# Earlier switch to two alternating PSUM banks for the hidden-activation transposes in the expert phase

A Trainium2 kernel in raw Bass, reviewed for correctness before it was run.

## The reference

~~~python
import numpy as np
import jax
import jax.numpy as jnp
def _softmax(x, axis=-1):
    return jax.nn.softmax(x, axis=axis)
def _gelu(x):
    return jax.nn.gelu(x, approximate=True)
def _silu(x):
    return jax.nn.silu(x)
def _sigmoid(x):
    return jax.nn.sigmoid(x)
def _layernorm(x, axis=-1, eps=1e-05):
    m = jnp.mean(x, axis=axis, keepdims=True)
    v = jnp.var(x, axis=axis, keepdims=True)
    return (x - m) / jnp.sqrt(v + eps)
def _scatter_add(tgt, idx, src, axis=0):
    return tgt.at[idx].add(src)
def _segment_sum(src, seg, n):
    return jax.ops.segment_sum(src, seg, n)
kernel_name = 'mk_decoder_postln_d1_seqx_r8_faa8b7'
def setup_inputs(seed: int=0):
    np.random.seed(seed)
    _w = jnp.asarray
    def _rec_inputs():
        import jax
        import jax.numpy as jnp
        _rk = jax.random.key(seed)
        x = -0.0002928 + 1 * jax.random.normal(jax.random.fold_in(_rk, 1), (8, 256, 128), jnp.float32)
        _lenS = 256 - jax.random.randint(jax.random.fold_in(_rk, 7), (8,), 0, max(1, 256 // 4) + 1, jnp.int32)
        _lenS2 = 256 - jax.random.randint(jax.random.fold_in(_rk, 8), (8,), 0, max(1, 256 // 4) + 1, jnp.int32)
        _ctx_1024P = jax.random.normal(jax.random.fold_in(_rk, 11), (8, 16, 128), jnp.float32)
        _ctx_1024c = jax.random.dirichlet(jax.random.fold_in(_rk, 511), 0.3 * jnp.ones((16,), jnp.float32), (8, 256))
        _ctx_1024t = jnp.einsum('bsk,bkd->bsd', _ctx_1024c, _ctx_1024P)
        _ctx_1024t = _ctx_1024t * jax.lax.rsqrt(jnp.mean(jnp.square(_ctx_1024t)) + 1e-12) * 0.953939
        ctx_1024 = -1.39393e-06 + 0.999914 * (_ctx_1024t + 0.3 * jax.random.normal(jax.random.fold_in(_rk, 611), (8, 256, 128), jnp.float32))
        return (x, ctx_1024)
    x, ctx_1024 = _rec_inputs()
    def _L0_attn_setup():
        import jax, jax.numpy as jnp
        import numpy as np
        DIM = 128
        D_STATE = 32
        HEADDIM = 64
        EXPAND = 2
        CHUNK = 64
        D_INNER = EXPAND * DIM
        NHEADS = D_INNER // HEADDIM
        ROPE_DIM = int(0.5 * D_STATE)
        D_IN_PROJ = 2 * D_INNER + 2 * D_STATE + NHEADS
        B_SZ = 4
        L = 512
        def _segsum(a):
            T = a.shape[-1]
            cs = jnp.cumsum(a, axis=-1)
            d = cs[..., :, None] - cs[..., None, :]
            mask = jnp.tril(jnp.ones((T, T), bool))
            return jnp.where(mask, d, -jnp.inf)
        def _rope(v):
            t = jnp.arange(v.shape[1], dtype=jnp.float32)
            inv_freq = 1.0 / 10000.0 ** (jnp.arange(0, ROPE_DIM, 2, dtype=jnp.float32) / ROPE_DIM)
            ang = t[:, None] * inv_freq[None, :]
            cos, sin = (jnp.cos(ang)[None], jnp.sin(ang)[None])
            vr, vp = (v[..., :ROPE_DIM], v[..., ROPE_DIM:])
            v1, v2 = (vr[..., 0::2], vr[..., 1::2])
            r = jnp.stack([v1 * cos - v2 * sin, v1 * sin + v2 * cos], axis=-1)
            return jnp.concatenate([r.reshape(vr.shape), vp], axis=-1)
        key = jax.random.key(seed)
        ks = jax.random.split(key, 8)
        return {'x': jax.random.normal(ks[0], (B_SZ, L, DIM), jnp.float32), 'ln_w': jnp.ones((DIM,), jnp.float32), 'ln_b': jnp.zeros((DIM,), jnp.float32), 'W_in': jax.random.normal(ks[1], (DIM, D_IN_PROJ), jnp.float32) * 0.02, 'dt_bias': jax.random.uniform(ks[2], (NHEADS,), jnp.float32, -4.0, -1.0), 'A_log': jnp.log(jax.random.uniform(ks[3], (NHEADS,), jnp.float32, 1.0, 16.0)), 'D': jax.random.normal(ks[4], (NHEADS,), jnp.float32) * 0.1 + 1.0, 'rms_w': jnp.ones((D_INNER,), jnp.float32), 'W_out': jax.random.normal(ks[5], (D_INNER, DIM), jnp.float32) * 0.02}
    _L0_attn_all = _L0_attn_setup()
    _L0_attn_in = {k: v for k, v in _L0_attn_all.items() if k in ('ln_w', 'ln_b', 'W_in', 'dt_bias', 'A_log', 'D', 'rms_w', 'W_out')}
    del _L0_attn_all
    def _L0_xattn_setup():
        import jax, jax.numpy as jnp
        import numpy as np
        D_MODEL = 128
        NUM_HEAD = 16
        key = jax.random.key(seed)
        ks = jax.random.split(key, 11)
        B, S, D = (2, 256, D_MODEL)
        s = 0.02
        return {'Q': jax.random.normal(ks[0], (B, S, D), jnp.float32), 'K': jax.random.normal(ks[1], (B, S, D), jnp.float32), 'V': jax.random.normal(ks[2], (B, S, D), jnp.float32), 'Wq': jax.random.normal(ks[3], (D, D), jnp.float32) * s, 'bq': jnp.zeros((D,), jnp.float32), 'Wk': jax.random.normal(ks[4], (D, D), jnp.float32) * s, 'bk': jnp.zeros((D,), jnp.float32), 'Wv': jax.random.normal(ks[5], (D, D), jnp.float32) * s, 'bv': jnp.zeros((D,), jnp.float32), 'Wo': jax.random.normal(ks[6], (D, D), jnp.float32) * s, 'bo': jnp.zeros((D,), jnp.float32)}
    _L0_xattn_all = _L0_xattn_setup()
    _L0_xattn_in = {k: v for k, v in _L0_xattn_all.items() if k in ('Wq', 'bq', 'Wk', 'bk', 'Wv', 'bv', 'Wo', 'bo')}
    del _L0_xattn_all
    def _L0_ffn_setup():
        import jax, jax.numpy as jnp
        import numpy as np
        E = 8
        TOPK = 2
        D = 128
        F = 512
        B, S = (2, 64)
        def _gmm(x, W, expert_onehot):
            return jnp.einsum('te,td,edf->tf', expert_onehot, x, W)
        key = jax.random.key(seed)
        k1, k2, k3, k4, k5 = jax.random.split(key, 5)
        scale_d = 1.0 / np.sqrt(D)
        scale_f = 1.0 / np.sqrt(F)
        return {'inputs': jax.random.normal(k1, (B, S, D), jnp.float32), 'gate_kernel': jax.random.normal(k2, (D, E), jnp.float32) * scale_d, 'w0': jax.random.normal(k3, (E, D, F), jnp.float32) * scale_d, 'w1': jax.random.normal(k4, (E, D, F), jnp.float32) * scale_d, 'wo': jax.random.normal(k5, (E, F, D), jnp.float32) * scale_f}
    _L0_ffn_all = _L0_ffn_setup()
    _L0_ffn_in = {k: v for k, v in _L0_ffn_all.items() if k in ('gate_kernel', 'w0', 'w1', 'wo')}
    del _L0_ffn_all
    return {'x': x, 'ctx_1024': ctx_1024, 'L0_attn_ln_w': _L0_attn_in['ln_w'], 'L0_attn_ln_b': _L0_attn_in['ln_b'], 'L0_attn_W_in': _L0_attn_in['W_in'], 'L0_attn_dt_bias': _L0_attn_in['dt_bias'], 'L0_attn_A_log': _L0_attn_in['A_log'], 'L0_attn_D': _L0_attn_in['D'], 'L0_attn_rms_w': _L0_attn_in['rms_w'], 'L0_attn_W_out': _L0_attn_in['W_out'], 'L0_xattn_Wq': _L0_xattn_in['Wq'], 'L0_xattn_bq': _L0_xattn_in['bq'], 'L0_xattn_Wk': _L0_xattn_in['Wk'], 'L0_xattn_bk': _L0_xattn_in['bk'], 'L0_xattn_Wv': _L0_xattn_in['Wv'], 'L0_xattn_bv': _L0_xattn_in['bv'], 'L0_xattn_Wo': _L0_xattn_in['Wo'], 'L0_xattn_bo': _L0_xattn_in['bo'], 'L0_ffn_gate_kernel': _L0_ffn_in['gate_kernel'], 'L0_ffn_w0': _L0_ffn_in['w0'], 'L0_ffn_w1': _L0_ffn_in['w1'], 'L0_ffn_wo': _L0_ffn_in['wo']}
def reference(x, ctx_1024, L0_attn_ln_w, L0_attn_ln_b, L0_attn_W_in, L0_attn_dt_bias, L0_attn_A_log, L0_attn_D, L0_attn_rms_w, L0_attn_W_out, L0_xattn_Wq, L0_xattn_bq, L0_xattn_Wk, L0_xattn_bk, L0_xattn_Wv, L0_xattn_bv, L0_xattn_Wo, L0_xattn_bo, L0_ffn_gate_kernel, L0_ffn_w0, L0_ffn_w1, L0_ffn_wo):
    import jax
    import jax.numpy as jnp
    def _L0_attn_ref(x, ln_w, ln_b, W_in, dt_bias, A_log, D, rms_w, W_out):
        import jax, jax.numpy as jnp
        import numpy as np
        DIM = 128
        D_STATE = 32
        HEADDIM = 64
        EXPAND = 2
        CHUNK = 64
        D_INNER = EXPAND * DIM
        NHEADS = D_INNER // HEADDIM
        ROPE_DIM = int(0.5 * D_STATE)
        D_IN_PROJ = 2 * D_INNER + 2 * D_STATE + NHEADS
        B_SZ = 4
        L = 512
        def _segsum(a):
            T = a.shape[-1]
            cs = jnp.cumsum(a, axis=-1)
            d = cs[..., :, None] - cs[..., None, :]
            mask = jnp.tril(jnp.ones((T, T), bool))
            return jnp.where(mask, d, -jnp.inf)
        def _rope(v):
            t = jnp.arange(v.shape[1], dtype=jnp.float32)
            inv_freq = 1.0 / 10000.0 ** (jnp.arange(0, ROPE_DIM, 2, dtype=jnp.float32) / ROPE_DIM)
            ang = t[:, None] * inv_freq[None, :]
            cos, sin = (jnp.cos(ang)[None], jnp.sin(ang)[None])
            vr, vp = (v[..., :ROPE_DIM], v[..., ROPE_DIM:])
            v1, v2 = (vr[..., 0::2], vr[..., 1::2])
            r = jnp.stack([v1 * cos - v2 * sin, v1 * sin + v2 * cos], axis=-1)
            return jnp.concatenate([r.reshape(vr.shape), vp], axis=-1)
        B, Ls, _ = x.shape
        mu = jnp.mean(x, -1, keepdims=True)
        var = jnp.var(x, -1, keepdims=True)
        h = (x - mu) * jax.lax.rsqrt(var + 1e-06) * ln_w + ln_b
        zxbcdt = h @ W_in
        z = zxbcdt[..., :D_INNER]
        xs = jax.nn.silu(zxbcdt[..., D_INNER:2 * D_INNER])
        Bc = jax.nn.silu(zxbcdt[..., 2 * D_INNER:2 * D_INNER + D_STATE])
        Cc = jax.nn.silu(zxbcdt[..., 2 * D_INNER + D_STATE:2 * D_INNER + 2 * D_STATE])
        dt = jax.nn.softplus(zxbcdt[..., -NHEADS:] + dt_bias)
        Bc, Cc = (_rope(Bc), _rope(Cc))
        A = -jnp.exp(A_log)
        xh = xs.reshape(B, Ls, NHEADS, HEADDIM)
        nc = Ls // CHUNK
        Xc = (xh * dt[..., None]).reshape(B, nc, CHUNK, NHEADS, HEADDIM)
        a = (dt * A).reshape(B, nc, CHUNK, NHEADS).transpose(0, 3, 1, 2)
        Bk = Bc.reshape(B, nc, CHUNK, D_STATE)
        Ck = Cc.reshape(B, nc, CHUNK, D_STATE)
        A_cs = jnp.cumsum(a, axis=-1)
        Lmat = jnp.exp(_segsum(a))
        scores = jnp.einsum('bcln,bcsn->bcls', Ck, Bk)
        M = scores[:, None] * Lmat
        Yd = jnp.einsum('bhcls,bcshp->bclhp', M, Xc)
        decay_states = jnp.exp(A_cs[..., -1:] - A_cs)
        states = jnp.einsum('bcln,bhcl,bclhp->bchpn', Bk, decay_states, Xc)
        states = jnp.concatenate([jnp.zeros_like(states[:, :1]), states], axis=1)
        dc = jnp.exp(_segsum(jnp.pad(A_cs[..., -1], ((0, 0), (0, 0), (1, 0)))))
        states_in = jnp.einsum('bhzc,bchpn->bzhpn', dc, states)[:, :-1]
        Yo = jnp.einsum('bcln,bchpn,bhcl->bclhp', Ck, states_in, jnp.exp(A_cs))
        y = (Yd + Yo).reshape(B, Ls, NHEADS, HEADDIM) + xh * D[None, None, :, None]
        y = y.reshape(B, Ls, D_INNER)
        y = y * jax.nn.silu(z)
        y = y * jax.lax.rsqrt(jnp.mean(y * y, -1, keepdims=True) + 1e-06) * rms_w
        return x + y @ W_out
    def _L0_xattn_ref(Q, K, V, Wq, bq, Wk, bk, Wv, bv, Wo, bo):
        import jax, jax.numpy as jnp
        import numpy as np
        D_MODEL = 128
        NUM_HEAD = 16
        b, s, d = Q.shape
        h = NUM_HEAD
        hd = d // h
        q = (Q @ Wq.T + bq).reshape(b, s, h, hd)
        k = (K @ Wk.T + bk).reshape(b, s, h, hd)
        v = (V @ Wv.T + bv).reshape(b, s, h, hd)
        atten = jnp.einsum('bqhd,bkhd->bhqk', q, k) / jnp.sqrt(jnp.float32(hd))
        atten = jax.nn.softmax(atten, axis=3)
        out = jnp.einsum('bhqk,bkhv->bqhv', atten, v).reshape(b, s, d)
        return out @ Wo.T + bo
    def _L0_ffn_ref(inputs, gate_kernel, w0, w1, wo):
        import jax, jax.numpy as jnp
        import numpy as np
        E = 8
        TOPK = 2
        D = 128
        F = 512
        B, S = (2, 64)
        def _gmm(x, W, expert_onehot):
            return jnp.einsum('te,td,edf->tf', expert_onehot, x, W)
        dtype = inputs.dtype
        gate_logits = jnp.einsum('bsd,de->bse', inputs, gate_kernel)
        weights, selected_experts = jax.lax.top_k(gate_logits, TOPK)
        weights = jax.nn.softmax(weights.astype(jnp.float32), axis=-1).astype(dtype)
        inputs_2d = jnp.reshape(inputs, (-1, D))
        flat_sel = jnp.ravel(selected_experts)
        sort_idx = jnp.argsort(flat_sel)
        rep = jnp.repeat(inputs_2d, TOPK, axis=0)
        sorted_hidden = jnp.take(rep, sort_idx, axis=0)
        T = flat_sel.shape[0]
        group_sizes = jnp.zeros((E,), jnp.int32).at[flat_sel].add(1)
        expert_ids = jnp.repeat(jnp.arange(E), group_sizes, total_repeat_length=T)
        onehot = jax.nn.one_hot(expert_ids, E, dtype=dtype)
        layer_1 = _gmm(sorted_hidden, w0, onehot)
        layer_2 = _gmm(sorted_hidden, w1, onehot)
        intermediate = jax.nn.silu(layer_1) * layer_2
        layer_3 = _gmm(intermediate, wo, onehot)
        unsort = jnp.take(layer_3, jnp.argsort(sort_idx), axis=0)
        combined = unsort * jnp.ravel(weights)[:, None]
        out = jnp.sum(combined.reshape(-1, TOPK, D), axis=1)
        return out.reshape(inputs.shape).astype(dtype)
    x = _layernorm(x + _L0_attn_ref(x, L0_attn_ln_w, L0_attn_ln_b, L0_attn_W_in, L0_attn_dt_bias, L0_attn_A_log, L0_attn_D, L0_attn_rms_w, L0_attn_W_out), axis=-1)
    x = _layernorm(x + _L0_xattn_ref(x, ctx_1024, ctx_1024, L0_xattn_Wq, L0_xattn_bq, L0_xattn_Wk, L0_xattn_bk, L0_xattn_Wv, L0_xattn_bv, L0_xattn_Wo, L0_xattn_bo), axis=-1)
    x = _layernorm(x + _L0_ffn_ref(x, L0_ffn_gate_kernel, L0_ffn_w0, L0_ffn_w1, L0_ffn_wo), axis=-1)
    return x
_drawn_inputs = setup_inputs
def setup_inputs(seed=0):
    import zlib
    import numpy as np
    out = dict(_drawn_inputs(seed))
    spreads = {'L0_attn_ln_w': (1.0, 0.2),
     'L0_attn_ln_b': (0.0, 0.1),
     'L0_attn_rms_w': (1.0, 0.2),
     'L0_xattn_bq': (0.0, 0.8),
     'L0_xattn_bk': (0.0, 0.8),
     'L0_xattn_bv': (0.0, 0.1),
     'L0_xattn_bo': (0.0, 0.1)}
    factors = {'L0_attn_dt_bias': 4.858, 'L0_attn_A_log': 8.0, 'L0_xattn_Wq': 8.0, 'L0_xattn_Wk': 6.169}
    for name, (base, spread) in spreads.items():
        noise = np.random.default_rng([zlib.crc32(name.encode()), seed]).standard_normal(out[name].shape)
        drawn = base * np.exp(spread * noise) if base else spread * noise
        out[name] = jnp.asarray(drawn.astype(out[name].dtype))
    for name, factor in factors.items():
        out[name] = (out[name] * factor).astype(out[name].dtype)
    return out
~~~

## The kernel before

This version passed the check below.

Parts that the change does not touch are left out, as marked.

~~~python
from contextlib import ExitStack
import itertools
import numpy as np
import concourse.bass as bass
from concourse import mybir
F32 = mybir.dt.float32
F32R = mybir.dt.float32r
I32 = mybir.dt.int32
U32 = mybir.dt.uint32
BF16 = mybir.dt.bfloat16
ACT = mybir.ActivationFunctionType
ALU = mybir.AluOpType
AX_X = mybir.AxisListType.X
P = 128
B = 8
S = 256
D = 128
NT = B * S // P
TPS = S // P
DI = 256
NS = 32
NH = 4
HP = DI // NH
ROPE = NS // 2
DZ = 2 * DI + 2 * NS
DIN = DZ + NH
AH = 16
HD = D // AH
GJ = 4
GR = AH // GJ
RING = 4
NP = 4
PAIRS_B = AH // 2
NPAIR = PAIRS_B * B
LEAD = 13
NE = 8
FF = 512
FC = FF // P
BANK = 512
TOPK = 2
T = B * S
SLOT_TILES = TOPK * T // P + NE - 1
LT = T // P
PAIRS = T * TOPK
FULL_BATCHES = (5, 7)
FULL_TILES = [-(-(b * S * TOPK - NE * (P - 1)) // P) for b in FULL_BATCHES]
LAST_PART = len(FULL_BATCHES)
PART_BATCHES = (*FULL_BATCHES, B)
TILE_GROUPS = [slice(t, u) for t, u in zip([0, *FULL_TILES], [*FULL_TILES, SLOT_TILES])]
ROW, ROW_CODE, ROW_WEIGHT = D + 2, D, D + 1
EXPERT_ROWS = T + P
SLOT_ROWS = P + NE * EXPERT_ROWS
W_HEAD, W_REST, W_OUT, W_ALL = 0, 2 * FF, 4 * FF, 6 * FF
W_RING = NT * D // FF
PIECES = 3 * NE
XG, AHEAD = 8, 4
XT, TURNED_AHEAD, DOWN_LAG, HS = 3, 2, 3, 3
SCALE = 1.0 / float(np.sqrt(np.float32(HD)))
LEADS_IN = 33
FIRST_TILES, FIRST_PACE, PACE = 7, 3, 4
GROUP = 4
TURNED_SUMS = 2
END_TILES = (0, 5, 10, 14, 16)
LAGS = (('load_queries', 12), ('query', 11), ('turn_x1', 10), ('mix_norm', 9), ('mix_residual', 7), ('mix_project', 7), ('turn_mixed', 6))
TILE_LAGS = (('mix_square', 5), ('mix', 3), ('mix_matrix', 0), ('mix_exps', -1), ('scale_inputs', -5), ('mask_decays', -3), ('load_sums', -10))
FIRST_STEP = -LEADS_IN - 10
SPLIT_LAG, ROWS_LAG = 0, 3
COLUMN_HALVES = (slice(0, P // 2), slice(P // 2, P))
# ... lines 69 to 76 left out
Y_RING = 6
# ... lines 78 to 92 left out
class Bank:
    def __init__(self, queue):
        self.queue, self.sem, self.value = queue, None, 0
    def freed_at(self, sem, value):
        self.sem, self.value = sem, value
    def wait(self):
        if self.sem is not None:
            self.queue.wait_ge(self.sem, self.value)
def tile_step(t):
    return FIRST_PACE * min(t, FIRST_TILES) + PACE * max(t - FIRST_TILES, 0) - LEADS_IN
def mixer_step(n):
    for stage, lag in LAGS:
# ... lines 105 to 112 left out
                yield stage, t
def after_attention(n):
    for (stage, lag), sooner in zip(AFTER, SOONER):
        for b in range(B):
            if n == PAIRS_B * (b + 1) + 1 + (sooner if b >= SOON_FROM else lag):
                yield from stage(b)
def whole(name):
    return lambda b: ((name, b),)
def half(name, part):
    return lambda b: ((name, b, part),)
AFTER = (
    (lambda b: (("rank_chosen", b), ("place_chosen", b)), 13),
    (lambda b: (("gate_top", b), ("choose", b)), 9),
    (whole("split_x2"), 8),
    (whole("x2_norm"), 7),
    (whole("out_project"), 6),
    (whole("turn_heads"), 5),
    (half("divide", 1), 3),
    (half("divide", 0), 2),
    (half("evacuate", 1), 0),
)
SOONER = (10, 9, 7, 6, 5, 4, 3, 2, 0)
SOON_FROM = B - 2
CHOSEN_BY_POOL = B - 1
COUNTED = PAIRS_B * FULL_BATCHES[0] + 1 + 13
END_HALVES = {
    0: (("silu_table",), ("weigh", NPAIR // 2 - 1, 0), ("split_x2", B - 2)),
    1: (("weigh", NPAIR // 2 - 1, 1), ("evacuate", B - 1, 1)),
    2: (("gate_top", B - 2), ("choose", B - 2)),
    4: (("divide", B - 1, 0),),
    5: (("rank_chosen", B - 2), ("place_chosen", B - 2)),
    6: (("divide", B - 1, 1),),
    7: (("count_tiles", 1),),
    8: (("turn_heads", B - 1),),
    9: (("rank_tiles", 1),),
    10: (("out_project", B - 1),),
    11: (("place_tiles", 1),),
    12: (("x2_norm", B - 1),),
    14: (("split_x2", B - 1),),
    16: (("gate_top", B - 1), ("choose", B - 1)),
    18: (("rank_chosen", B - 1), ("place_chosen", B - 1)),
    20: (("count_tiles", 2),),
    21: (("rank_tiles", 2),),
    22: (("place_tiles", 2),),
}
LAST_MIXER = tile_step(NT - 1) + LAGS[0][1]
def front_order():
    yield "norm_inputs", 0
    for i in range(NT + 1):
        if i < NT:
            yield "turn_normed", i
        if i >= 1:
            yield "project", i - 1
        if i % 2 == 1:
            yield "turn_context", i // 2
        elif i >= 2:
            yield "keys_values", i // 2 - 1
            yield "rotate", i // 2 - 1
        if i in (0, 2, 4):
            yield "norm_inputs", i // 2 + 1
    yield "softplus",
    for g in range(NT // GROUP):
        yield "turn_bc", g
    yield "score_tiles",
    yield "sums",
def expert_halves():
    for i in range(SLOT_TILES + DOWN_LAG):
        first, second = [], []
        if i + AHEAD < SLOT_TILES:
            first.append(("load_tile", i + AHEAD))
        if i < SLOT_TILES:
            first.append(("up", i))
        if i >= DOWN_LAG:
            second.append(("down", i - DOWN_LAG))
        if i + TURNED_AHEAD < SLOT_TILES:
            second.append(("turn_x2", i + TURNED_AHEAD))
        if 1 <= i <= SLOT_TILES:
            second.append(("turn_hidden", i - 1))
        yield first
        yield second
def tiles_step(n):
    for stage, lag in (("count_tiles", 1), ("rank_tiles", 2), ("place_tiles", 3)):
        if n == COUNTED + lag:
            yield stage, 0
    if n == NPAIR - 4:
        for i in range(AHEAD):
            yield "load_tile", i
    if n == NPAIR - 2:
        for i in range(TURNED_AHEAD):
            yield "turn_x2", i
        yield "expert_of", 0
def middle_order():
    piece = 0
    for n in range(FIRST_STEP, NPAIR):
        quad, odd = divmod(n, 2)
        exps = n if 0 <= n < NPAIR else None
        maxima = n + LEAD if 0 <= n + LEAD < NPAIR else None
        if exps is not None or maxima is not None:
            yield "scores", exps, maxima
# ... lines 212 to 235 left out
    for h, half_tile in enumerate(expert_halves()):
        yield from END_HALVES.get(h, ())
        yield from half_tile
HALF_SET, ZO_SET, E_SET, ZEROS_SET, VALS_ONES, ROUTE_CONSTS, W_OUT_SET = 1, 3, 4, 5, 6, 10, 12
ONE_SET, SP_IN, DT_READY, A_READY, AV_ZERO = 1, 2, 3, 4, 5
SP_EXP, SP_LN, NEG_A_EXP, CS_SET, DEC_SET = 1, 2, 3, 4, 7
SUMS_MM, CS_T = 1, 2
USED, SELECTED, ADDRESSED = 6, 7, 8
RANKED, ADDRESSES = 5, 6
SIGNALS = (
# ... lines 246 to 250 left out
    "r2 ln2_var ln2_in ln2 x2 x2_t x2T rows_x2 gate_mm logit ge topped chosen compared rank_mm counted w_hi w_lo "
    "xg_t xT_hi xT_lo up_mm sil hid turn_mm hsT_hi hsT_lo down_mm y_half y_add "
    "end_var end_in end_scaled end_ln out_act out_dve"
).split()
ARRIVALS = (
# ... lines 256 to 259 left out
def build(nc, A, out):
    ctx = ExitStack()
    with ctx:
        def sb(name, shape, dt=F32):
            return ctx.enter_context(nc.sbuf_tensor(name, shape, dt))
        psum = ctx.enter_context(nc.psum_tensor("banks", [P, 8, BANK], F32))
        def bank(n, k=1):
            return psum[:, n, :] if k == 1 else psum[:, n:n + k, :].rearrange("p k n -> p (k n)")
        s = {name: ctx.enter_context(nc.semaphore(f"s_{name}")) for name in SIGNALS}
        a = {name: ctx.enter_context(nc.semaphore(f"a_{name}")) for name in ARRIVALS}
        TE, V, C, G = nc.tensor, nc.vector, nc.scalar, nc.gpsimd
        EXPS, MAXIMA, AV, MISC, Y_SUMS, MIX = bank(0, 2), bank(2, 2), bank(4), bank(5), bank(6), bank(7)
# ... lines 272 to 326 left out
        def msb(name, shape, dt=F32):
            return mixer.enter_context(nc.sbuf_tensor(name, shape, dt))
# ... lines 329 to 366 left out
        q_dram = nc.dram_tensor("q_dram", [B, P, NP, S], F32, kind="Internal").ap()
        k_dram = nc.dram_tensor("k_dram", [B, P, NP, S], F32, kind="Internal").ap()
        y_dram = nc.dram_tensor("y_dram", [PAIRS + Y_RING * P, D], F32, kind="Internal").ap()
        slots_dram = nc.dram_tensor("slots_dram", [SLOT_ROWS, ROW], F32, kind="Internal").ap()
        cs_dram = nc.dram_tensor("cs_dram", [NT * NH, P], F32, kind="Internal").ap()
# ... lines 372 to 375 left out
        work = ctx_in[:, :, :].rearrange("p t d -> p (t d)")
        decay = work[:, 0:3 * NH * P].rearrange("p (r h l) -> p r h l", r=3, h=NH)
        yT = w_in[:, 0:TPS * 2 * P].rearrange("p (k c l) -> p k c l", k=TPS, c=2)
        x2T = cT[:, 1, :]
        x2 = x_in
        oT = r2_oT[:, S:2 * S]
        r2 = r2_oT[:, 0:S].rearrange("p (k d) -> p k d", k=TPS)
        x1b = cT[:, 0, :].rearrange("p (k d) -> p k d", k=TPS)
        w_raw = work.rearrange("p (r n) -> p r n", n=FF)
        y_slot, y_half = x1[:, 0:Y_RING, :], x1[:, Y_RING:Y_RING + 2, :]
        to_slots = x1[:, Y_RING + 2, 0:SLOT_TILES]
        flat_q = scores_in[:, :, :, :].rearrange("p n r s -> p (n r s)")
        xg_end, xT_end = XG * ROW, XG * ROW + 2 * XT * D
        xg = flat_q[:, 0:xg_end].bitcast(F32).rearrange("p (n d) -> p n d", n=XG)
        xT = flat_q[:, xg_end:xT_end].rearrange("p (n i c) -> p n i c", n=XT, i=2)
        hs_at = RING * GR * S
        hsT = flat_q[:, hs_at:hs_at + 2 * HS * FF].rearrange("p (n i c) -> p n i c", n=HS, i=2)
        sil = work[:, 0:2 * FF].rearrange("p (n c) -> p n c", n=2)
        hid = work[:, 2 * FF:4 * FF].rearrange("p (n c) -> p n c", n=2)
        all_weights = w_split[:, :, :].rearrange("p e n -> p (e n)")
        y_back = [x1[:, :, :],
                  vals[:, :, :, :].rearrange("p t h d -> p (t h d)")[:, 0:NT * D].rearrange("p (t d) -> p t d", d=D)]
        def probs(n):
            return probs_all[:, n % 4]
        def in_group(t):
            return slice(32 * (t % GROUP), 32 * (t % GROUP) + NS), t // GROUP
        def tiles(ap):
            return ap.rearrange("b (t p) d -> p (b t) d", p=P)
        def y_rows(k):
            return y_dram[Y_RING * P + k * T:Y_RING * P + (k + 1) * T].rearrange("(p t) d -> p t d", t=NT)
        def end_groups():
            for g in range(len(END_TILES) - 1):
                yield g, slice(END_TILES[g], END_TILES[g + 1])
        W_FIRST, W_KV, W_REST_N = 16, 16, 16 * 2
        INIT = 16 * 3
        MAX_ROWS = 16
        def sums_turned(t):
            return (AV, MISC)[t]
        def second_slot(n):
            return n - LEAD > LAST_MIXER and (n - LEAD - LAST_MIXER) % 2 == 1
        def maxima_of(n):
            return bank(6, 2) if second_slot(n) else MAXIMA
        def up_bank(i, j):
            return bank(2 * ((i + 1) % 2) + j)
        def hidden_bank(i):
            return bank(4) if i < FULL_TILES[-1] else bank(4 + i % 2)
        def tile_sums(part):
            sums = bank(2) if part == 0 else MISC
            at = sums[0:1, P:P + 2 * P].rearrange("p (i c) -> p i c", i=2)[:, :, 0:len(range(SLOT_TILES)[TILE_GROUPS[part]])]
            return sums[:, 0:1], at
        def tile_counts(part):
            if part:
                return count[:, :], used_s[:, :]
            return bank(2)[:, 2 * NE:3 * NE], bank(2)[:, NE:NE + 1]
        def tile_ready(i):
            return 3 * sum(i >= n for n in FULL_TILES) + ADDRESSED
        def shared(i):
            y, turned = bank(6 + i % 2)[:, 0:2 * D], bank(6 + i % 2)[:, 2 * D:3 * D]
            return y, turned
        def all_scattered(q):
            for r in range(Y_RING):
                q.wait_ge(a[f"y_out{r}"], 16 * len(range(r, SLOT_TILES, Y_RING)))
        def sync_program():
            q, SY = Queue(nc.sync), nc.sync
            def load_tiles(dst, name, t0, n, sem):
                SY.dma_start(dst[:, t0:t0 + n, :], tiles(A[name])[:, t0:t0 + n, :]).then_inc(sem, 16)
            load_tiles(x_in, "x", 0, 4, a["rows0"])
            load_tiles(x_in, "x", 4, 4, a["rows1"])
            load_tiles(ctx_in, "ctx_1024", 0, 8, a["ctx_g0"])
            SY.dma_start(mix_params[:, :], A["mix"]).then_inc(a["w_rest"], 16)
            load_tiles(x_in, "x", 8, 4, a["rows2"])
            load_tiles(x_in, "x", 12, 4, a["rows3"])
            load_tiles(ctx_in, "ctx_1024", 8, 8, a["ctx_g1"])
            SY.dma_start(rest[:, :], A["rest"]).then_inc(a["w_rest"], 16)
            q.wait_ge(s["consts_g"], ZO_SET)
            for i, dram in enumerate((q_dram, k_dram)):
                SY.dma_start(dram.rearrange("b p c q -> p c b q")[:, 3],
                             zo[:, i, :].unsqueeze(1).to_broadcast([P, B, S])).then_inc(a["init_dram"], 16)
            q.wait_ge(s["consts_g"], ZEROS_SET)
            SY.dma_start(slots_dram[0:P, :], zeros[:, :]).then_inc(a["init_dram"], 16)
            def keys_values(b):
                slot = b % 2
                head, rest = (split_qk[:, slot, i, :].bitcast(F32) for i in range(2))
                q.wait_ge(s["split_hi"], b + 1)
                SY.dma_start(k_dram[b, :, 0:3:2, :], head.unsqueeze(1).to_broadcast([P, 2, S])).then_inc(a[f"kw{slot}"], 16)
                q.wait_ge(s["split_lo"], b + 1)
                SY.dma_start(k_dram[b, :, 1, :], rest).then_inc(a[f"kw{slot}"], 16)
            def query(b):
                slot = b % 2
                head, rest = (split_qk[:, slot, i, :].bitcast(F32) for i in range(2))
                q.wait_ge(s["split_hi"], B + b + 1)
# ... lines 467 to 507 left out
            def load_tile(i):
                q.wait_ge(s["steps_v"], tile_ready(i))
                for r in range(2):
                    batches = range(r, PART_BATCHES[sum(i >= n for n in FULL_TILES)], 2)
                    q.wait_ge(a[f"slots{r}"], 16 * len(batches) * TOPK * TPS)
                q.wait_ge(a["init_dram"], INIT + 16 * NE * (i >= FULL_TILES[-1]))
                q.wait_ge(s["exp_mm"], PAIRS_B * (FULL_BATCHES[0] + 1))
                q.wait_ge(s["y_add"], i - XG + 1)
                at = SY.value_load(tile_at[0:1, 1, i:i + 1], min_val=0, max_val=SLOT_ROWS - P)
                SY.dma_start(xg[:, i % XG, :], slots_dram[bass.ds(at, P), :]).then_inc(a[f"g{i % XG}"], 16)
            def load_weights(n):
# ... lines 519 to 525 left out
                if i < 2:
                    SY.dma_start(w_raw[:, r, :], A[f"L0_ffn_w{i}"][e]).then_inc(a[f"e{r}"], 16)
                else:
                    SY.dma_start(w_raw[:, r, :].rearrange("p (c d) -> p c d", c=FC),
                                 A["L0_ffn_wo"][e].rearrange("(c p) d -> p c d", p=P)).then_inc(a[f"e{r}"], 16)
# ... lines 531 to 546 left out
        def tensor_program():
            q = Queue(nc.tensor)
            misc, mix_bank = Bank(q), Bank(q)
            misc.freed_at(s["fall"], TURNED_SUMS)
            def turn_normed(t):
                slot = t % 2
                q.wait_ge(a["w_first"], W_FIRST)
                q.wait_ge(s["xn"], t + 1)
                q.wait_ge(s["hT"], t - 1)
                TE.transpose(bank(slot)[:, 0:P], xn[:, t, :], ident).then_inc(s["xn_t"], 1)
            def project(t):
                slot = t % 2
                pb = bank(2 + 2 * slot, 2)
                q.wait_ge(s["hT"], t + 1)
                q.wait_ge(s["proj"], t - 1)
# ... lines 562 to 564 left out
            def turn_context(b):
                q.wait_ge(a[f"ctx_g{b // 4}"], 16)
                q.wait_ge(s["valsb"], TPS * b)
                for k in range(TPS):
                    m = TE.transpose(bank(6)[:, k * P:(k + 1) * P], ctx_in[:, TPS * b + k, :], ident)
                m.then_inc(s["ctx_t"], 1)
            def keys_values(b):
# ... lines 572 to 574 left out
                q.wait_ge(s["split_lo"], b)
                TE.matmul(bank(7)[:, 0:S], wk[:, :], cT[:, slot, :], start=True, stop=True).then_inc(s["kv_mm"], 1)
                for k in range(TPS):
                    m = TE.matmul(bank(6)[:, S + k * P:S + (k + 1) * P], cT[:, slot, k * P:(k + 1) * P], wv[:, :],
                                  start=True, stop=True)
                m.then_inc(s["kv_mm"], 1)
            def turn_bc(g):
# ... lines 582 to 584 left out
                for i in range(2):
                    m = TE.transpose(bank(g)[:, i * P:(i + 1) * P],
                                     rot[:, i, GROUP * g:GROUP * (g + 1), :].rearrange("p t n -> p (t n)"), ident)
                m.then_inc(s["bc_t"], 1)
            def sums():
# ... lines 590 to 592 left out
                a_flat = a_raw[:, :, :].rearrange("p t h -> p (t h)")
                TE.matmul(bank(6)[0:NT * NH, 0:P], a_flat, causal, start=True, stop=True)
                TE.matmul(bank(7)[:, 0:NT * NH], after, a_flat, start=True, stop=True).then_inc(s["steps_pe"], 1)
                q.wait_ge(s["steps_a"], CS_SET)
                TE.transpose(bank(6)[:, P:P + NT * NH], cs_rows[:, :], ident[0:NT * NH, 0:NT * NH]).then_inc(s["steps_pe"], 1)
                q.wait_ge(s["steps_a"], CS_SET + 2)
                for t in range(TURNED_SUMS):
# ... lines 600 to 602 left out
            def score_tiles():
                q.wait_ge(s["bcT"], NT // GROUP)
                for t in range(NT):
                    at, g = in_group(t)
                    m = TE.matmul(bank(t % GROUP)[:, g * P:(g + 1) * P], bcT[at, g, 0, :], bcT[at, g, 1, :],
                                  start=True, stop=True, tile_position=(at.start, 0))
                m.then_inc(s["score_mm"], 1)
            def mix_matrix(t):
                b, k = divmod(t, TPS)
                if k == 0:
                    at, _ = in_group(t + 1)
                    q.wait_ge(s["steps_a"], DEC_SET)
                    q.wait_ge(s["xdec"], b + 1)
                    mix_bank.wait()
                    TE.matmul(MIX[at, 0:DI], rot[:, 0, t, :], xdec[:, b % 2].rearrange("p h c -> p (h c)"),
                              start=True, stop=True, tile_position=(0, at.start)).then_inc(s["state_mm"], 1)
# ... lines 619 to 636 left out
            def turn_mixed(b):
                bb = b % 2
                q.wait_ge(s["y_gated"], TPS * b + 2)
                q.wait_ge(s["yT"], b)
                mix_bank.wait()
                for k in range(TPS):
                    for c in range(2):
# ... lines 644 to 646 left out
            def mix_project(b):
                q.wait_ge(s["yT"], b + 1)
                q.wait_ge(s["consts_g"], W_OUT_SET)
                mix_bank.wait()
                for k in range(TPS):
                    for c in range(2):
# ... lines 653 to 655 left out
            def turn_x1(b):
                q.wait_ge(s["x1"], TPS * b + 2)
                mix_bank.wait()
                for k in range(TPS):
                    m = TE.transpose(MIX[:, k * P:(k + 1) * P], x1[:, TPS * b + k, :], ident)
                m.then_inc(s["x1_t"], 1)
                mix_bank.freed_at(s["x1T"], b + 1)
            def query(b):
                mix_bank.wait()
                q.wait_ge(s["x1T"], b + 1)
                TE.matmul(MIX[:, S:2 * S], wq[:, :], x1T[:, :], start=True, stop=True).then_inc(s["q_mm"], 1)
# ... lines 667 to 683 left out
            def scores(n, later):
                if later is not None:
                    b = later // PAIRS_B
                    q.wait_ge(a[f"qr{b % RING}"], 64 * (b // RING + 1))
                    q.wait_ge(a[f"kr{b % RING}"], 64 * (b // RING + 1))
                    slots = 2 if later - LEAD > LAST_MIXER else 1
                    q.wait_ge(s["nmax"], later - slots + 1)
                    if second_slot(later):
                        q.wait_ge(s["y_sum"], NT)
                        mix_bank.wait()
                    q.wait_ge(s["score"], GROUP)
                if n is not None:
# ... lines 696 to 709 left out
            def maxima_out(b):
                q.wait_ge(s["nm_split"], 2 * (b + 1))
                misc.wait()
                for k in range(TPS):
                    m = TE.transpose(MISC[0:2 * AH, k * P:(k + 1) * P],
                                     nm_parts[:, k].rearrange("p j i r -> p (j i r)").bitcast(F32), ident)
                m.then_inc(s["nm_t"], 1)
                misc.freed_at(s["nm_out"], b + 1)
            def weigh(quad, k):
                b, r = divmod(quad, GR)
# ... lines 720 to 730 left out
            def divide(b, half):
                q.wait_ge(s["av_lo"], b + 1)
                q.wait_ge(s["av_hi"], b + 1)
                misc.wait()
                for g in range(4):
                    m = TE.transpose(MISC[:, g * P:(g + 1) * P], avT[:, g * S + half * P:g * S + (half + 1) * P], ident)
                m.then_inc(s["heads_t"], 1)
                misc.freed_at(s["o_norm"], TPS * b + half + 1)
            def turn_heads(b):
                q.wait_ge(s["o_norm"], TPS * b + 2)
                misc.wait()
                for k in range(TPS):
                    m = TE.transpose(MISC[:, k * P:(k + 1) * P], o_sb[:, k, :], ident)
                m.then_inc(s["o_t"], 1)
                misc.freed_at(s["oT"], b + 1)
            def out_project(b):
                misc.wait()
                q.wait_ge(s["oT"], b + 1)
                for k in range(TPS):
                    m = TE.matmul(MISC[:, k * P:(k + 1) * P], oT[:, k * P:(k + 1) * P], wo[:, :], start=True, stop=True)
                m.then_inc(s["wo_mm"], 1)
                misc.freed_at(s["r2"], b + 1)
            def split_x2(b):
                q.wait_ge(s["x2"], TPS * b + 2)
                misc.wait()
                for k in range(TPS):
                    m = TE.transpose(MISC[:, k * P:(k + 1) * P], x2[:, TPS * b + k, :], ident)
                m.then_inc(s["x2_t"], 1)
                misc.freed_at(s["x2T"], b + 1)
            def gate_top(b):
                misc.wait()
                q.wait_ge(s["x2T"], b + 1)
                for k in range(TPS):
# ... lines 764 to 766 left out
                m.then_inc(s["gate_mm"], 1)
                misc.freed_at(s["logit"], b + 1)
            def rank_chosen(b):
                q.wait_ge(s["chosen"], b + 1)
                q.wait_ge(s["consts_g"], ROUTE_CONSTS)
                misc.wait()
                for t in range(TPS):
                    for u in range(t):
# ... lines 775 to 779 left out
                m.then_inc(s["rank_mm"], 1)
                misc.freed_at(s["counted"], b + 1)
            def rank_tiles(part):
                q.wait_ge(s["steps_v"], 3 * part + USED)
                q.wait_ge(s["consts_g"], ROUTE_CONSTS)
                if part == 0:
                    q.wait_ge(s["nmax"], NPAIR)
                else:
                    misc.wait()
                TE.matmul(tile_sums(part)[0], before_b[:, :], used_b[:, :], start=True, stop=True).then_inc(s["steps_pe"], 1)
                if part:
                    misc.freed_at(s["steps_v"], 3 * part + SELECTED)
            def place_tiles(part):
                at, tiles_of = tile_sums(part)[1], TILE_GROUPS[part]
                q.wait_ge(s["steps_v"], 3 * part + SELECTED)
                if part:
                    misc.wait()
                    misc.freed_at(s["steps_v"], 3 * part + ADDRESSED)
                TE.matmul(at[:, 0, :], rest[:, EXPERT_OFFSET], to_slots[:, tiles_of], start=True, stop=True)
                TE.matmul(at[:, 1, :], rest[:, ROW_BASE], to_slots[:, tiles_of], start=True, stop=True).then_inc(s["steps_pe"], 1)
            def turn_x2(i):
                q.wait_ge(a[f"g{i % XG}"], 16 * (i // XG + 1))
                q.wait_ge(s["nmax"], NPAIR)
                q.wait_ge(s["xT_lo"], i - 1)
                q.wait_ge(s["y_add"], i - 2 * TURNED_AHEAD - 1)
                TE.transpose(shared(i)[1], xg[:, i % XG, 0:D], ident).then_inc(s["xg_t"], 1)
            expert_at = {}
            def expert_of(i):
                q.wait_ge(s["steps_v"], tile_ready(i))
                expert_at[i] = TE.value_load(tile_at[0:1, 0, i:i + 1], min_val=0, max_val=(NE - 1) * W_ALL)
            def up(i):
                q.wait_ge(s["xT_hi"], i + 1)
                q.wait_ge(s["xT_lo"], i + 1)
                q.wait_ge(s["hid"], i - 1)
                q.wait_ge(s["w_lo"], PIECES)
                if i == 1:
                    q.wait_ge(s["probs"], NPAIR)
                for n, (xh, c) in enumerate(((0, W_HEAD), (0, W_REST), (1, W_HEAD))):
                    for j in range(2):
                        m = TE.matmul(up_bank(i, j), xT[:, i % XT, xh, :],
                                      all_weights[:, c + j * FF:][:, bass.ds(expert_at[i], FF)], start=n == 0, stop=n == 2)
                    if n == 1 and i + 1 < SLOT_TILES:
                        expert_of(i + 1)
                m.then_inc(s["up_mm"], 1)
            def turn_hidden(i):
                slot = i % 2
                q.wait_ge(s["hid"], i + 1)
                q.wait_ge(s["av_lo"], B)
                q.wait_ge(s["av_hi"], B)
                q.wait_ge(s["hsT_lo"], i if i < FULL_TILES[-1] else i - 1)
                for c in range(FC):
                    m = TE.transpose(hidden_bank(i)[:, c * P:(c + 1) * P], hid[:, slot, c * P:(c + 1) * P], ident)
                m.then_inc(s["turn_mm"], 1)
            def down(i):
                slot = i % HS
                yb, _ = shared(i)
                q.wait_ge(s["hsT_hi"], i + 1)
                q.wait_ge(s["hsT_lo"], i + 1)
                q.wait_ge(s["xT_lo"], min(i + 2 * TURNED_AHEAD + 1, SLOT_TILES))
                q.wait_ge(s["y_add"], i - 1)
                for c in range(FC):
                    w = all_weights[:, W_OUT + 2 * c * D:][:, bass.ds(expert_at[i], 2 * D)]
                    TE.matmul(yb[:, 0:2 * D], hsT[:, slot, 0, c * P:(c + 1) * P], w, start=c == 0, stop=False)
                    m = TE.matmul(yb[:, 0:D], hsT[:, slot, 1, c * P:(c + 1) * P],
                                  all_weights[:, W_OUT + 2 * c * D:][:, bass.ds(expert_at[i], D)],
                                  start=False, stop=c == FC - 1)
                m.then_inc(s["down_mm"], 1)
            front = dict(turn_normed=turn_normed, project=project, turn_context=turn_context, keys_values=keys_values,
                         turn_bc=turn_bc, sums=sums, score_tiles=score_tiles)
            for stage, *at in front_order():
                if stage in front:
                    front[stage](*at)
            middle = dict(mix_matrix=mix_matrix, mix=mix, turn_mixed=turn_mixed, mix_project=mix_project,
                          turn_x1=turn_x1, query=query, scores=scores, maxima_out=maxima_out, weigh=weigh,
                          divide=divide, turn_heads=turn_heads, out_project=out_project, split_x2=split_x2,
                          gate_top=gate_top, rank_chosen=rank_chosen, rank_tiles=rank_tiles, place_tiles=place_tiles,
                          turn_x2=turn_x2, expert_of=expert_of, up=up, turn_hidden=turn_hidden, down=down)
            for stage, *at in middle_order():
                if stage in middle:
                    middle[stage](*at)
        def vector_program():
            q = Queue(nc.vector)
            own = Own(q, s["own_v"])
            def norm_inputs(g):
                tt = range(4 * g, 4 * g + 4)
                q.wait_ge(a[f"rows{g}"], 16)
                for t in tt:
                    own.step(V.bn_stats(stats[:, t, :], x_in[:, t, :]))
                own.settle()
                for t in tt:
                    V.bn_aggr(mv[:, t, :], stats[:, t, :]).then_inc(s["var"], 1)
                if g:
                    return
                q.wait_ge(s["rstd"], 1)
                for t in tt:
                    V.tensor_scalar(xn[:, t, :], x_in[:, t, :], mv[:, t, 0:1], rstd[:, t:t + 1],
                                    ALU.subtract, ALU.mult).then_inc(s["xn"], 1)
            def project(t):
                q.wait_ge(s["proj"], t + 1)
                q.wait_ge(a["w_first"], W_FIRST)
                pb = bank(2 + 2 * (t % 2), 2)
                V.tensor_tensor(dts[:, t, :], pb[:, DZ:DIN], dt_bias[:, :], ALU.add).then_inc(s["dts"], 1)
            def keys_values(b):
                slot = b % 2
                q.wait_ge(s["split_hi"], b + 1)
                V.scalar_tensor_tensor(split_qk[:, slot, 1, :], bank(7)[:, 0:S], kv[:, B_K],
                                       split_qk[:, slot, 0, :].bitcast(F32), ALU.add, ALU.subtract).then_inc(s["split_lo"], 1)
                q.wait_ge(s["kv_mm"], 2 * b + 2)
                q.wait_ge(s["consts_g"], VALS_ONES)
                for k in range(TPS):
                    V.tensor_tensor(
                        vals[:, TPS * b + k, :, 0:HD], bank(6)[:, S + k * P:S + (k + 1) * P].rearrange("p (h d) -> p h d", d=HD),
                        bv[:, :].rearrange("p (h d) -> p h d", d=HD), ALU.add).then_inc(s["valsb"], 1)
            def rotate(b):
# ... lines 894 to 904 left out
            def softplus():
# ... lines 906 to 921 left out
                own.settle()
                V.scalar_tensor_tensor(dts_flat, dts_flat, 0.0, sp_l[:, :], ALU.max, ALU.add).then_inc(s["steps_v"], 1)
                q.wait_ge(s["steps_a"], NEG_A_EXP)
                q.wait_ge(s["steps_v"], DT_READY)
                V.scalar_tensor_tensor(a_raw[:, :, :], dts[:, :, :], -1.0, neg_a[:, :].unsqueeze(1).to_broadcast([P, NT, NH]),
                                       ALU.mult, ALU.mult).then_inc(s["steps_v"], 1)
            def score_tiles():
                q.wait_ge(s["score_mm"], 1)
                for j in range(GROUP):
                    V.tensor_tensor(scores[:, j::GROUP, :], bank(j).rearrange("p (g l) -> p g l", l=P),
                                    causal.unsqueeze(1).to_broadcast([P, NT // GROUP, P]), ALU.mult).then_inc(s["score"], 1)
            def mix_matrix(t):
# ... lines 934 to 985 left out
            def maxima(n):
# ... lines 987 to 990 left out
                q.wait_ge(s["nm_split"], 2 * (b - 1))
                V.tensor_reduce(most, maxima_of(n).rearrange("p (j k q) -> p j k q", j=2, k=TPS), AX_X, ALU.max,
                                negate=True).then_inc(s["nmax"], 1)
            def split_maxima(b):
# ... lines 995 to 1034 left out
            def gate_top(b):
# ... lines 1036 to 1039 left out
                for k in range(TPS):
                    own.step(V.max(top[:, k, :], logit[:, k, :]))
                own.settle()
                for k in range(TPS):
# ... lines 1044 to 1084 left out
            def count_tiles(part):
# ... lines 1086 to 1095 left out
                own.settle()
                first_row = rest[:, ROW_BASE if part == LAST_PART else FULL_BASE]
                own.step(V.tensor_scalar(used, rows_of[:, :], first_row, in_full[:, :], ALU.is_gt, ALU.subtract))
                own.settle()
# ... lines 1100 to 1120 left out
            def turn_hidden(i):
# ... lines 1122 to 1124 left out
                V.tensor_tensor(hsT[:, i % HS, 1, :], hidden_bank(i), hsT[:, i % HS, 0, :].bitcast(F32),
                                ALU.subtract).then_inc(s["hsT_lo"], 1)
            def turn_x2(i):
                q.wait_ge(s["xT_hi"], i + 1)
# ... lines 1129 to 1132 left out
                own.step(V.tensor_tensor(scatter_u[:, i:i + 1], xg[:, i % XG, ROW_CODE:ROW_CODE + 1], spare_rows[:, i:i + 1],
                                         ALU.max))
            def down(i):
                q.wait_ge(s["y_half"], i + 1)
# ... lines 1137 to 1169 left out
        def scalar_program():
# ... lines 1171 to 1181 left out
            def project(t):
                q.wait_ge(s["proj_mm"], t + 1)
                C.activation(proj[:, t, :], bank(2 + 2 * (t % 2), 2)[:, 0:DZ], ACT.Silu).then_inc(s["proj"], 1)
            def turn_context(b):
                q.wait_ge(s["ctx_t"], b + 1)
                q.wait_ge(s["kv_mm"], 2 * (b - 1))
                C.activation(cT[:, b % 2, :], bank(6)[:, 0:S], ACT.Identity).then_inc(s["cT"], 1)
            def keys_values(b):
                slot = b % 2
                q.wait_ge(s["kv_mm"], 2 * b + 1)
                q.wait_ge(a["w_kv"], W_KV)
                q.wait_ge(a[f"kw{slot}"], 32 * (b // 2))
                C.activation(split_qk[:, slot, 0, :], bank(7)[:, 0:S], ACT.Identity, bias=kv[:, B_K]).then_inc(s["split_hi"], 1)
            def softplus():
                C.preload_act_table_set("natural_log_exp_and_others")
# ... lines 1197 to 1203 left out
            def turn_bc(g):
                q.wait_ge(s["bc_t"], g + 1)
                C.activation(bcT[:, g].rearrange("p i l -> p (i l)"), bank(g)[:, 0:2 * P], ACT.Identity).then_inc(s["bcT"], 1)
            def sums():
                q.wait_ge(s["steps_pe"], SUMS_MM)
                C.activation(cs_rows[:, :], bank(6)[0:NT * NH, 0:P], ACT.Identity).then_inc(s["steps_a"], 1)
                C.activation(dec[:, :, :].rearrange("p t h -> p (t h)"), bank(7)[:, 0:NT * NH], ACT.Exp).then_inc(s["steps_a"], 1)
                q.wait_ge(s["steps_pe"], CS_T)
                turned = bank(6)[:, P:P + NT * NH]
# ... lines 1213 to 1505 left out
_INS = ["x", "ctx_1024", "L0_ffn_w0", "L0_ffn_w1", "L0_ffn_wo"]
# ... lines 1507 to 1520 left out
def kernel(**inputs):
# ... lines 1522 to 1525 left out
    aps = {n: nc.dram_tensor(f"in_{n}", a.shape, F32, kind="ExternalInput").ap() for n, a in arrays.items()}
    out = nc.dram_tensor("out", (B, S, D), F32, kind="ExternalOutput").ap()
# ... lines 1528 to 1531 left out
~~~

## The change

The expert phase transposes each tile's hidden activations through PSUM bank 4 only, and before this change starts alternating banks 4 and 5 at tile `FULL_TILES[-1]`. Bank 5 is `MISC`, which the routing and attention tail uses until the last `END_HALVES` entry. The change derives `TURNED_ALONE` from that table, so that alternation begins soon after `MISC` falls idle, and adds one `misc.wait()` at the switch. More tiles then transpose without waiting for the previous tile's evacuation.

~~~diff
--- before.py
+++ after.py
@@ -154,8 +154,9 @@
     20: (("count_tiles", 2),),
     21: (("rank_tiles", 2),),
     22: (("place_tiles", 2),),
 }
+TURNED_ALONE = max(END_HALVES) // 2 + 1
 LAST_MIXER = tile_step(NT - 1) + LAGS[0][1]
 def front_order():
     yield "norm_inputs", 0
     for i in range(NT + 1):
@@ -417,9 +418,9 @@
             return bank(6, 2) if second_slot(n) else MAXIMA
         def up_bank(i, j):
             return bank(2 * ((i + 1) % 2) + j)
         def hidden_bank(i):
-            return bank(4) if i < FULL_TILES[-1] else bank(4 + i % 2)
+            return bank(4) if i < TURNED_ALONE else bank(4 + i % 2)
         def tile_sums(part):
             sums = bank(2) if part == 0 else MISC
             at = sums[0:1, P:P + 2 * P].rearrange("p (i c) -> p i c", i=2)[:, :, 0:len(range(SLOT_TILES)[TILE_GROUPS[part]])]
             return sums[:, 0:1], at
@@ -825,9 +826,11 @@
                 slot = i % 2
                 q.wait_ge(s["hid"], i + 1)
                 q.wait_ge(s["av_lo"], B)
                 q.wait_ge(s["av_hi"], B)
-                q.wait_ge(s["hsT_lo"], i if i < FULL_TILES[-1] else i - 1)
+                q.wait_ge(s["hsT_lo"], i if i < TURNED_ALONE else i - 1)
+                if i == TURNED_ALONE:
+                    misc.wait()
                 for c in range(FC):
                     m = TE.transpose(hidden_bank(i)[:, c * P:(c + 1) * P], hid[:, slot, c * P:(c + 1) * P], ident)
                 m.then_inc(s["turn_mm"], 1)
             def down(i):
~~~

## The check

The check is the build for the chip, then a run in the instruction-level simulator with its race detector on. The run must end, and the outputs must be finite and agree with the reference within bounds. The ways it can end:

A. it passes
B. a data race: two accesses to the same memory (SBUF, PSUM or DRAM) that nothing orders, a PSUM bank conflict among them
C. a semaphore race: a wait that different increments can meet, or an increment or clear that is not ordered with a wait and can change what the wait sees
D. deadlock or hang: instructions wait on each other for ever, whether the build finds the cycle, the simulator stops, or the run times out
E. NaN or inf turns up in an output or on the way
F. wrong values: finite, but they differ from the reference by more than the check allows
G. a read of memory that was never written or still holds another tile's data, or an access out of bounds
H. the build refuses the kernel: no space, an operand or instruction that the hardware rules do not allow, or a check of the builder such as low-precision accumulation
I. the chip stops the program with an error

## The review, before the run

**Constants.** `FULL_TILES` is ceil(1544/128) = 13 and ceil(2568/128) = 21, and `SLOT_TILES` is 39. The largest `END_HALVES` key is 22, so `TURNED_ALONE = 22 // 2 + 1` is 12. The switch point moves from tile 21 to tile 12, from odd to even.

**Bank 5 (`MISC`), handover.** The last user is `place_tiles` of part 2, at half 22. It records `misc.freed_at(s["steps_v"], 3 * part + ADDRESSED)`, which is 14. `turn_hidden(12)` runs at half 27, later in TensorE's order, and its `misc.wait()` waits for that 14. Tile 13 is the first in bank 5 and follows in the same queue. Safe.

The wait cannot hang if VectorE walks `middle_order()` as TensorE does. VectorE's part-2 placement is at half 22, and nothing it needs is behind TensorE's half 27.

**Other banks.** `up_bank` uses 0 to 3 and `shared` uses 6 and 7. Nothing else in the expert phase touches 4 or 5 after the attention tail. `av_lo` and `av_hi` still guard bank 4 against the attention sums.

**Bank 4 across the switch: the place that deserves the least trust.** TensorE writes a tile's transposes. ScalarE then presumably reads them for `hsT_hi`, and VectorE reads them for `hsT_lo` (`V.tensor_tensor(hsT[:, i % HS, 1, :], hidden_bank(i), ...)`). The relaxed wait `hsT_lo >= i - 1` proves tiles 0 to i-2 drained. It is enough only if tile i-1 sits in the other bank.

- Before: tile 20 used bank 4 and tile 21 used `bank(4 + 1)`, with wait 20. Tile 22 returned to bank 4 with wait 21, which covers tile 20. Correct, because 21 is odd.
- After: tile 11 is below 12 and uses bank 4. Tile 12 uses `bank(4 + 12 % 2)`, also bank 4. Its wait is `hsT_lo >= 11`, which covers tiles 0 to 10. Draining tile 11 raises `hsT_lo` to 12, and that is not awaited.
- Tile 13 uses bank 5. Tile 14 uses bank 4 with wait 13, which covers tile 12. Only the 11-to-12 step is exposed.

**Whether another wait orders it.** VectorE's order from half 24 is `up(12)`, `down(9)`, `turn_x2(14)`, `turn_hidden(11)`. TensorE's main waits after it issues `turn_hidden(11)` are:

- `up(13)`: `xT_hi` and `xT_lo` 14, `hid` 12. All come earlier.
- `down(10)`: `hsT_hi` and `hsT_lo` 11, `y_add` 9, `xT_lo` min(10+5, 39) = 15. The last is VectorE's `turn_x2(14)`, just before its `turn_hidden(11)`.
- `turn_x2(15)`: `xT_lo` 14, `y_add` 10. The latter belongs to `down(9)`, again earlier.
- `turn_hidden(12)`: `hid` 13 comes from `up(12)`, and `steps_v` 14 from half 22. Both are earlier.

No wait reaches the `hsT_lo` read of tile 11, nor ScalarE's `hsT_hi` read of it. TensorE may overwrite bank 4 while either engine reads it, on all 128 partitions. The Trainium skill's "PSUM — Partial Sum Buffer" page says a TensorE write overlapping another engine's access to the same bank and quadrant is a collision, not arbitrated. TensorE's intervening matmuls may separate the accesses in time, but timing is not an ordering.

**Other checks.**
- `hid` has two slots and `hsT` three. Their guards do not depend on the switch point, so they are unchanged.
- `hidden_bank(i)` is one shared helper, so producer and consumers agree on the bank.
- Semaphore increments and totals are unchanged. No wait exceeds what will be posted.
- Shapes, dtypes and numerics are unchanged. Each tile's transposes write all 512 columns, so no unwritten read appears.

The remaining doubt is the omitted VectorE and ScalarE code. It would have to drain tile 11 before `turn_x2(14)` to close the gap, which the shown stage order does not suggest.

Chances: A 9%, B 84%, C 1%, D 2%, E 0.5%, F 2%, G 0.5%, H 0.5%, I 0.5%.

Forecast: B

## The result

The version failed with a data race.

~~~text
PsumBankConflict: PSUM bank conflict (core 0): PE WRITE(banks) and the earlier Activation READ(banks) both use PSUM bank 4, partitions 0-31, and nothing orders them: the earlier instruction is Activation instruction #325 and engine PE is only synchronized with Activation instructions through #324. Two engines may not access one 2048-byte PSUM bank within the same 32-partition quadrant at the same time, reads included and whether or not their bytes overlap (here partitions 0-127 on Activation and 0-127 on PE): the bank is one single-ported RAM per partition and the hardware does not arbitrate. On trn2 the NEFF runs to completion and NRT reports TRAINIUM_NC_ERROR_TYPE_PSUM_COLLISION (NRT_EXEC_COMPLETED_WITH_ERR, code 1004), a colliding read can return corrupted data and a colliding Activation or DVE write is mostly dropped; measured for every pairing of a PE write, an Activation read or write and a DVE read or write in one block, clean across quadrants and across banks. Order the two with a semaphore wait, or put them on different banks. (neuron-cc's scheduler fences such pairs, in a pass concourse does not run; Tile serializes the accesses to each PSUM bank.)
Prior Instruction I-8477 : ACT Activation wait:S[s_turn_mm]>=12 out=[dt.float32r@scores_in_set+6144:[[8192, 128], [1, 512]]] in=[dt.float32@banks_set+2048:[[4096, 128], [1, 512]], 0, 1, 0] func=ActivationFunctionType.Identity  update:S[s_hsT_hi]++1
Current Instruction I-3874 :  PE Matmult wait:S[s_steps_v]>=14 out=[dt.float32@banks_set+2048:[[4096, 128], [1, 128]]] in=[dt.float32@first_set:[[714, 128], [1, 128]], dt.float32@ctx_in_set+1024:[[2048, 128], [1, 128]]] start_tensor_calc=True stop_tensor_calc=True is_transpose=True tile_size=(128, 128) tile_position=(0, 0) 
~~~

## The repair

A later version passed the same check. Against the failing version:

~~~diff
--- before.py
+++ after.py
@@ -149,19 +149,19 @@
     11: (("place_tiles", 1),),
     12: (("x2_norm", B - 1),),
     14: (("split_x2", B - 1),),
     16: (("gate_top", B - 1), ("choose", B - 1)),
     18: (("rank_chosen", B - 1), ("place_chosen", B - 1)),
     20: (("count_tiles", 2),),
     21: (("rank_tiles", 2),),
     22: (("place_tiles", 2),),
 }
-TURNED_ALONE = max(END_HALVES) // 2 + 1
+TURNED_ALONE = max(END_HALVES) // 2 | 1
 LAST_MIXER = tile_step(NT - 1) + LAGS[0][1]
 def front_order():
     yield "norm_inputs", 0
     for i in range(NT + 1):
         if i < NT:
             yield "turn_normed", i
         if i >= 1:
             yield "project", i - 1
         if i % 2 == 1:
~~~

## Why

**The fault.** The changed switch point `TURNED_ALONE = max(END_HALVES) // 2 + 1` has the wrong parity for two of the three lines that use it. With a largest key of 22 it is 12.

Those two lines are:

- `return bank(4) if i < TURNED_ALONE else bank(4 + i % 2)`
- `q.wait_ge(s["hsT_lo"], i if i < TURNED_ALONE else i - 1)`

From the switch on, the second line lets tile i start once tiles 0 to i-2 are drained. That is enough only if tile i-1 sits in the other bank. Tile 11 is below the switch and uses bank 4. Tile 12 is at the switch and uses `bank(4 + 12 % 2)`, which is bank 4 again. Its wait is `hsT_lo` >= 11, met when tile 10 is drained. Tile 11's evacuation is the twelfth increment and is not awaited.

The old switch point, `FULL_TILES[-1]`, is 21. It is odd, so tile 21 went straight to bank 5 while tile 20 stayed in bank 4.

**How the message follows.** Both instructions use `banks_set+2048` in float32 elements, and 4 * 512 = 2048 is bank 4.

The earlier one is the ScalarE copy that waits `S[s_turn_mm]>=12`. `turn_mm` rises once per tile, so it evacuates tile 11. Its output `scores_in_set+6144` agrees: `hs_at` is 4 * 4 * 256 = 4096, each `hsT` slot is 1024 wide, and the offset of 2048 is slot 2 = 11 % 3.

The later one is a TensorE transpose with input `ctx_in_set+1024`. That is `hid` slot 0, so the tile is even. Its `S[s_steps_v]>=14` is the value that `place_tiles(2)` records, 3 * 2 + 8, and the new `misc.wait()` waits for it only at tile 12. The write covers the first 128 columns, so it is the first of tile 12's four transposes.

TensorE is synchronized with ScalarE through #324 and the read is #325. In `expert_halves`, the last stage before `turn_hidden(11)` is `turn_x2(14)`. `down(10)` waits `xT_lo` >= min(10 + 5, 39) = 15, which reaches that stage and no further. That #324 belongs to it fits the count, but the ScalarE lines are not printed.

**The repair.** It changes one line: `TURNED_ALONE = max(END_HALVES) // 2 | 1`. `//` binds tighter than `|`, so this is 11 | 1 = 11, and for any table it is odd.

- Tile 10 stays in bank 4. Tile 11 goes to bank 5 with `hsT_lo` >= 10, so it cannot touch tile 10's bank.
- Tile 12 goes to bank 4 with `hsT_lo` >= 11, which covers tile 10. From there the banks alternate.
- `misc.wait()` now stands at the first tile that really uses bank 5. `turn_hidden(11)` is at half 25, after `place_tiles(2)` at half 22, so the recorded value 14 is the last one.

This cures the fault: the two accesses the tool named are now in different banks, and every reuse of a bank has a wait. The `misc.wait()` line had no part in the race. It guards the handover of bank 5, and the repair leaves it unchanged.

**Not settled.** The message shows one pair only. VectorE's `hsT_lo` subtraction reads tile 11 from the same bank and follows from the same gap, but no message shows it. Keeping 12 and waiting for `hsT_lo` >= i at the switch tile should also close the gap (not run).

## On a chip

It could do harm on a chip: the Trainium skill's "PSUM — Partial Sum Buffer" page says a TensorE write overlapping another engine's read of the same bank and quadrant is not arbitrated, can give wrong data to the reader and ends with status 1004, and the tool message says the same. Whether the two accesses meet in time here, with the matmuls of `up(13)` and `down(10)` and the transpose of `turn_x2(15)` between tile 11's transposes and tile 12's in TensorE's order, is not run.

## The review in hindsight

The review was right, and the step that decided it was testing the relaxed wait at the one trip where the rule changes: "Tile 12 uses `bank(4 + 12 % 2)`, also bank 4. Its wait is `hsT_lo >= 11`, which covers tiles 0 to 10." It then listed TensorE's waits between the two transposes and found that the nearest, `xT_lo` 15 in `down(10)`, stops at `turn_x2(14)`, one stage short. The tool's #324 against #325 fits that.

It also named ScalarE's `hsT_hi` read beside VectorE's, and the ScalarE read is the one reported. It correctly cleared the more conspicuous new risk, the handover of bank 5 through `misc.wait()`.

## What to carry to other kernels

When the trip at which a buffer starts to alternate is moved, work out the slot of the last old-style trip and of the first new-style trip: unless another wait orders the two trips, a wait relaxed by one trip holds only if those two differ. A switch point computed from a table can change parity, so force the parity in the expression or keep the full wait at the switch trip. For PSUM, check every engine that reads the bank against the next TensorE write, because unordered accesses by two engines to one bank and quadrant can conflict even between a read and a write of different bytes.
